# A change to a kernel

A Trainium2 kernel in Tile for eight cores. Each change is traced through the code before it is run; then its result is given, and at the end why.

## The inputs

From the reference program:

~~~python
kernel_name = 'mk_flamingo_gated_d1_seqx_r4_2bcc33'
~~~

The reference program's inputs, by name, type and shape, before any split over the cores:

~~~text
x: bfloat16 [8, 256, 512]
ctx_2048: bfloat16 [8, 256, 512]
mask_Bx1x2048_fk1: bfloat16 [8, 1, 512]
g_xattn: bfloat16 [1]
g_ffn: bfloat16 [1]
L0_xattn_Wq: bfloat16 [256, 256]
L0_xattn_bq: bfloat16 [256]
L0_xattn_Wk: bfloat16 [256, 256]
L0_xattn_bk: bfloat16 [256]
L0_xattn_Wv: bfloat16 [256, 256]
L0_xattn_bv: bfloat16 [256]
L0_ffn_Wr: bfloat16 [32, 512]
L0_ffn_U: bfloat16 [32, 512, 16]
L0_ffn_V: bfloat16 [32, 16, 512]
L0_ffn_attr: bfloat16 [32, 32]
L0_ffn_Wa: bfloat16 [1, 32]
~~~

## The kernel

This version passes the check below.

~~~python
from concourse import bass, mybir
from concourse.libnrt import PhysicalAddress
from concourse.masks import make_identity
from concourse.replica_groups import get_dma_mask_from_physical
import concourse.tile as tile
F32 = mybir.dt.float32
BF16 = mybir.dt.bfloat16
ALU = mybir.AluOpType
ACTF = mybir.ActivationFunctionType
ET = mybir.EngineType
AX = mybir.AxisListType
R8 = ("core_a", "core_b", "hbm")
T = 512
EPS = 1e-5
LIM_K, LIM_Q = 450.0, 200.0
def input_shard_spec():
    return {
        "x": (R8, None, None),
        "ctx_2048": (R8, None, None),
        "mask_Bx1x2048_fk1": (R8, None, None),
    }
def logical_to_phys(logical, node):
    for k in range(128):
        pa = PhysicalAddress.from_phys(k, node_id=node)
        if pa.to_logical() == logical:
            return pa
    raise AssertionError(logical)
def kernel(tc: tile.TileContext, ins: dict, outs: list) -> None:
    nc = tc.nc
    x_d, c_d, m_d = ins["x"], ins["ctx_2048"], ins["mask_Bx1x2048_fk1"]
    out = outs[0]
    V, G, S, P = nc.vector, nc.gpsimd, nc.scalar, nc.tensor
    FG = [(0, 128), (128, 64), (192, 64)]
    with (
        tc.sbuf_pool(name="const", bufs=1) as cp,
        tc.sbuf_pool(name="work", bufs=2) as wp,
        tc.sbuf_pool(name="epool", bufs=16) as ep,
        tc.psum_pool(name="ps_s", bufs=3) as ps_s,
        tc.psum_pool(name="ps_acc", bufs=1) as ps_acc,
        tc.psum_pool(name="ps_w", bufs=1) as ps_w,
    ):
        x_sb = cp.tile([128, 2, T], BF16, name="x_sb")
        ctx_sb = cp.tile([128, 2, T], BF16, name="ctx_sb")
        w_sb = cp.tile([128, 3, 2, 256], BF16, name="w_sb")
        bpad = cp.tile([1, 2, 16, 32], BF16, name="bpad")
        ident = cp.tile([128, 128], BF16, name="ident")
        ones = cp.tile([128, 128], BF16, name="ones")
        wT = cp.tile([128, 2, 2, 16, 32], BF16, name="wT")
        eps_t = cp.tile([128, 1], F32, name="eps_t")
        ones_t = cp.tile([128, 128], BF16, name="ones_t")
        bones = cp.tile([128, 4], BF16, name="bones")
        lim = cp.tile([128, 2], F32, name="lim")
        mhalf = cp.tile([128, 1], F32, name="mhalf")
        mone = cp.tile([128, 4], F32, name="mone")
        bvb = cp.tile([128, 256], BF16, name="bvb")
        msk = cp.tile([128, 4], BF16, name="msk")
        gg = cp.tile([128, 2], BF16, name="gg")
        wr_sb = cp.tile([32, T], BF16, name="wr_sb")
        attr_sb = cp.tile([32, 32], BF16, name="attr_sb")
        wa_sb = cp.tile([32, 1], BF16, name="wa_sb")
        with tc.manual_schedule(engines={ET.DVE, ET.Activation, ET.Pool, ET.SP}):
            nc.sync.dma_start(out=x_sb[:, 0], in_=x_d[0, 0:128, :])
            S.dma_start(out=x_sb[:, 1], in_=x_d[0, 128:256, :])
            V.memset(ones[:], 1.0)
            V.memset(bpad[:], 0.0)
            G.affine_select(ident[:], ones[:], [[-1, 128]], ALU.is_equal, 0.0, base=0, channel_multiplier=1)
            nc.sync.dma_start(out=w_sb[:, 0], in_=ins["L0_xattn_Wk"].rearrange("(a p) c -> p a c", p=128))
            S.dma_start(out=w_sb[:, 1], in_=ins["L0_xattn_Wq"].rearrange("(a p) c -> p a c", p=128))
            nc.sync.dma_start(out=ctx_sb[:], in_=c_d[0].rearrange("(a p) t -> p a t", p=128))
            V.memset(eps_t[:], EPS)
            V.memset(wT[:], 0.0)
            S.dma_start(out=bpad[:, 0, :, 0:16], in_=ins["L0_xattn_bk"].rearrange("(o h d) -> o h d", o=1, d=16))
            S.preload_act_table_set("natural_log_exp_and_others")
            nc.sync.dma_start(out=bpad[:, 1, :, 0:16], in_=ins["L0_xattn_bq"].rearrange("(o h d) -> o h d", o=1, d=16))
            nc.sync.dma_start(out=w_sb[:, 2], in_=ins["L0_xattn_Wv"].rearrange("(a p) c -> p a c", p=128))
            V.memset(bpad[:, 0, :, 16:17], 1.0)
            V.memset(bpad[:, 1, :, 17:18], 999424.0)
            V.memset(ones_t[:], 1.0 / T)
            V.memset(lim[:, 0:1], LIM_K)
            V.memset(lim[:, 1:2], LIM_Q)
            V.memset(mhalf[:], -0.5)
            G.memset(mone[:], -1.0)
            G.dma_start(out=msk[:], in_=m_d[0, 0].rearrange("(p c) -> p c", c=4))
            G.dma_start(out=gg[:, 0:1], in_=ins["g_xattn"].rearrange("(o c) -> o c", o=1).broadcast_to([128, 1]))
            G.dma_start(out=gg[:, 1:2], in_=ins["g_ffn"].rearrange("(o c) -> o c", o=1).broadcast_to([128, 1]))
            G.dma_start(out=bvb[:], in_=ins["L0_xattn_bv"].rearrange("(o c) -> o c", o=1).broadcast_to([128, 256]))
            nc.sync.dma_start(out=wr_sb[:], in_=ins["L0_ffn_Wr"][:, :])
            nc.sync.dma_start(out=attr_sb[:], in_=ins["L0_ffn_attr"][:, :])
            nc.sync.dma_start(out=wa_sb[:], in_=ins["L0_ffn_Wa"].rearrange("o a -> a o"))
        u_sb = cp.tile([128, 32, 64], BF16, name="u_sb")
        v_sb = cp.tile([128, 4, T], BF16, name="v_sb")
        st = cp.tile([128, 2, V.BN_STATS_DIM], F32, name="st")
        mv = cp.tile([128, 2, 2], F32, name="mv")
        rstd = cp.tile([128, 2], F32, name="rstd")
        wvT = cp.tile([128, 2, 256], BF16, name="wvT")
        bias = cp.tile([128, 8], F32, name="bias")
        kT = cp.tile([128, 4, T], BF16, name="kT")
        qT = cp.tile([128, 4, T], BF16, name="qT")
        vaug = cp.tile([128, 4, 16, 17], BF16, name="vaug")
        def w_half(wi, o, pool, tag, act=False):
            pt = pool.tile([128, 2, 128], BF16, name="pt", tag=tag)
            for a in range(2):
                P.transpose(pt[:, a], w_sb[:, wi, o, a * 128 : (a + 1) * 128], ident[:])
            dst = wT[:, wi, :, 8 * o : 8 * o + 8, 0:16]
            src = pt[:].rearrange("p a (h d) -> p a h d", d=16)
            if wi == 0:
                V.tensor_copy(dst, src)
                return
            for a in range(2):
                if act:
                    S.activation(dst[:, a], src[:, a], ACTF.Copy, scale=rstd[:, a : a + 1])
                else:
                    V.tensor_scalar(dst[:, a], src[:, a], rstd[:, a : a + 1], None, ALU.mult)
        def project(i, which, pool, tag, act=False):
            src = ctx_sb if which == 0 else xc
            dst = kT if which == 0 else qT
            pp = pool.tile([128, T], F32, name="pp", tag=tag)
            for a in range(2):
                P.matmul(
                    pp[:],
                    wT[:, which, a].rearrange("p h d -> p (h d)")[:, i * 128 : (i + 1) * 128],
                    src[:, a],
                    start=a == 0,
                    stop=a == 1,
                )
            kq[i, which] = pp
            if act is not None:
                evac_kq(i, which, act)
        kq = {}
        sqk = {}
        okc, okn = {}, {}
        accs = {}
        unopened = set()
        def acc_of(i):
            if i not in accs:
                accs[i] = ps_acc.tile([128, T], F32, name="acc", tag="acc")
                unopened.add(i)
            return accs[i]
        def opens(i):
            if i in unopened:
                unopened.remove(i)
                return True
            return False
        def square(i, which, eng):
            t = cp.tile([128, T], BF16, name=f"sqk{which}{i}")
            src = (kT if which == 0 else qT)[:, i]
            eng.tensor_tensor(t[:], src, src, ALU.mult)
            sqk[i, which] = t
        def check_norms(i0):
            k = i0 // 2
            ch = acc_of(k)[:, 272:336].rearrange("p (w i c j) -> p w i c j", w=2, i=2, c=4)
            for w in range(2):
                for i in range(2):
                    for c in range(4):
                        P.matmul(
                            ch[:, w, i, c],
                            sqk[i0 + i, w][:, c * 128 : (c + 1) * 128],
                            bones[:],
                            start=opens(k),
                            stop=True,
                            skip_group_check=True,
                        )
            mx = cp.tile([128, 2], F32, name=f"mx{i0}")
            V.tensor_reduce(mx[:], ch.rearrange("p w i c j -> p w (i c j)"), AX.X, ALU.max)
            okc[i0] = cp.tile([128, 2], BF16, name=f"okc{i0}")
            V.tensor_tensor(okc[i0][:], mx[:], lim[:], ALU.is_le)
        def count_ok(i0):
            cn = accs[i0 // 2][0:1, 336:337]
            for w in range(2):
                P.matmul(
                    cn, okc[i0][:, w : w + 1], ones[:, 0:1], start=False, stop=w == 1, skip_group_check=True
                )
            okn[i0] = cp.tile([1, 1], mybir.dt.int32, name=f"okn{i0}")
            V.tensor_copy(okn[i0][:], cn)
        def evac_kq(i, which, act):
            pp = kq.pop((i, which))
            dst = kT if which == 0 else qT
            o = dst[:, i].rearrange("k (c p) -> k c p", c=4)
            r = pp[:].rearrange("k (p c) -> k c p", c=4)
            b = bias[:, 4 * which + i : 4 * which + i + 1]
            if act == "split":
                S.activation(o[:, 0:2], r[:, 0:2], ACTF.Identity, bias=b)
                V.tensor_scalar(o[:, 2:4], r[:, 2:4], b, None, ALU.add)
            elif act:
                S.activation(o, r, ACTF.Identity, bias=b)
            else:
                V.tensor_scalar(o, r, b, None, ALU.add)
        def v_weights(pool, tag):
            pt = pool.tile([128, 2, 256], BF16, name="ptv", tag=tag)
            for a in range(2):
                for o in range(2):
                    P.transpose(pt[:, a, o * 128 : (o + 1) * 128], w_sb[:, 2, o, a * 128 : (a + 1) * 128], ident[:])
            V.tensor_copy(wvT[:], pt[:])
        bvm = cp.tile([128, 4, 256], BF16, name="bvm")
        def v_half(h, pool, tag):
            pp = pool.tile([128, 2, 256], F32, name="ppv", tag=tag)
            for c in (2 * h, 2 * h + 1):
                for a in range(2):
                    P.matmul(
                        pp[:, c % 2],
                        ctx_sb[:, a].rearrange("k (p c) -> k c p", c=4)[:, c],
                        wvT[:, a],
                        start=a == 0,
                        stop=a == 1,
                    )
            for c in (2 * h, 2 * h + 1):
                V.scalar_tensor_tensor(
                    vaug[:, c, :, 0:16],
                    pp[:, c % 2].rearrange("p (h d) -> p h d", d=16),
                    msk[:, c : c + 1],
                    bvm[:, c].rearrange("p (h d) -> p h d", d=16),
                    ALU.mult,
                    ALU.add,
                )
        tg = cp.tile([128, 2], F32, name="tg")
        itmg = cp.tile([128, 4], F32, name="itmg")
        tmz = cp.tile([128, 4], F32, name="tmz")
        def gate_exp():
            S.activation(tg[:], gg[:], ACTF.Exp, scale=2.0)
        def gates():
            G.tensor_scalar(tg[:], tg[:], 1.0, None, ALU.add)
            G.tensor_tensor(tg[:], tg[:], mone[:, 0:2], ALU.pow)
            G.tensor_scalar(tg[:], tg[:], -2.0, 1.0, ALU.mult, ALU.add)
            G.tensor_scalar(itmg[:], msk[:], tg[:, 0:1], None, ALU.mult)
            G.tensor_scalar(tmz[:], itmg[:], 0.0, 1e-30, ALU.is_equal, ALU.mult)
            G.tensor_tensor(itmg[:], itmg[:], tmz[:], ALU.add)
            G.tensor_tensor(itmg[:], itmg[:], mone[:], ALU.pow)
        xc = cp.tile([128, 2, T], BF16, name="xc")
        xcT = cp.tile([128, 4, 256], BF16, name="xcT")
        wrr = cp.tile([128, 4, 32], BF16, name="wrr")
        wrT = cp.tile([128, 4, 34], BF16, name="wrT")
        G.memset(wrT[:, :, 32], 1.0 / T)
        G.memset(wrT[:, :, 33], -1.0 / T)
        aw = cp.tile([128, 32], F32, name="aw")
        def prep_x():
            pt = ps_w.tile([128, 2, 4, 128], BF16, name="ptx", tag="w")
            for a in range(2):
                for c in range(4):
                    P.transpose(pt[:, a, c], xc[:, a].rearrange("k (p c) -> k c p", c=4)[:, c], ident[:])
            for a in range(2):
                V.tensor_copy(xcT[:, :, a * 128 : (a + 1) * 128], pt[:, a])
        def prep_router():
            pt = acc_of(0)[:, 340:500].rearrange("p (c s) -> p c s", c=5)
            for c in range(4):
                P.matmul(
                    pt[:, c],
                    wr_sb[:].rearrange("k (p c) -> k c p", c=4)[:, c],
                    ident[0:32, 0:32],
                    start=opens(0),
                    stop=True,
                    skip_group_check=True,
                )
            P.matmul(pt[0:32, 4], attr_sb[:], ident[0:32, 0:32], start=False, stop=True, skip_group_check=True)
            V.tensor_copy(wrr[:], pt[:, 0:4])
            atT = cp.tile([32, 32], BF16, name="atT")
            V.tensor_copy(atT[:], pt[0:32, 4])
            war = cp.tile([32, 128], BF16, name="war")
            V.tensor_copy(war[:], wa_sb[:].broadcast_to([32, 128]))
            router_in.extend([war, atT])
        router_in = []
        def prep_attr():
            war, atT = router_in
            pz = accs[1][:, 340:404].rearrange("p (w s) -> p w s", w=2)
            P.matmul(pz[:, 0], war[:], atT[:], start=False, stop=True, skip_group_check=True)
            for c in range(4):
                P.matmul(pz[:, 1], ones_t[:], wrr[:, c], start=False, stop=c == 3, skip_group_check=True)
            awl = cp.tile([128, 32], F32, name="awl")
            V.tensor_copy(awl[:], pz[:, 0])
            V.tensor_tensor(
                wrT[:, :, 0:32], wrr[:], pz[:, 1].unsqueeze(1).broadcast_to([128, 4, 32]), ALU.subtract
            )
            S.activation(aw[:], awl[:], ACTF.Exp, scale=-1.0)
        def router_gate():
            V.tensor_scalar(aw[:], aw[:], 1.0, None, ALU.add)
            V.reciprocal(aw[:], aw[:])
        uc = cp.tile([128, 4, T], BF16, name="uc")
        um = cp.tile([128, T], BF16, name="um")
        def u_view(c):
            return u_sb[:, :, c * 16 : (c + 1) * 16].rearrange("p s r -> p r s")
        um_ps = []
        def prep_um(half):
            if half == 0:
                um_ps.append(ps_w.tile([128, T], F32, name="pm", tag="w"))
            pm = um_ps[0]
            for c in (2 * half, 2 * half + 1):
                P.matmul(pm[:].rearrange("p (r s) -> p r s", r=16), ones_t[:], u_view(c), start=c == 0, stop=c == 3)
            if half == 1:
                V.tensor_copy(um[:], pm[:])
        def prep_u(c):
            G.tensor_tensor(
                uc[:, c].rearrange("p (r s) -> p r s", r=16),
                u_view(c),
                um[:].rearrange("p (r s) -> p r s", r=16),
                ALU.subtract,
            )
        at_t = [cp.tile([128, 4, n], BF16, name=f"at{g}") for g, (lo, n) in enumerate(FG)]
        x2_t = [cp.tile([128, 4, n], BF16, name=f"x2_{g}") for g, (lo, n) in enumerate(FG)]
        sq_t = [cp.tile([128, 4, n], BF16, name=f"sq{g}") for g, (lo, n) in enumerate(FG)]
        GRP = [(0, 0), (0, 64), (1, 0), (2, 0)]
        lands = [cp.tile([128, 8, T * n // 128], BF16, name=f"land{g}") for g, (lo, n) in enumerate(FG)]
        with tc.collective(
            replica_groups=[list(range(8))], shared_outs=[l[:] for l in lands], sems=3
        ) as cc:
            es = {}
            tail = {}
            def burst(n, hold=False, pre=0, pairs=(0, 1)):
                i, c = divmod(n, 4)
                held = None
                for pair in pairs:
                    sp = ps_s.tile([128, 2, T], F32, name="sp", tag="sp")
                    if pair == pairs[0]:
                        for _ in range(pre):
                            P.matmul(sp[:, 0], ident[:], x_sb[:, 0], start=True, stop=True)
                    for jj in range(2):
                        j = pair * 2 + jj
                        P.matmul(
                            sp[:, jj],
                            kT[32 * j : 32 * j + 32, i, c * 128 : (c + 1) * 128],
                            qT[32 * j : 32 * j + 32, i, :],
                            start=True,
                            stop=True,
                        )
                    e = ep.tile([128, 2, T], BF16, name="e")
                    es[n, pair] = e
                    def act(e=e, sp=sp):
                        S.activation(e[:], sp[:], ACTF.Exp, scale=0.25)
                    if hold and pair == 1:
                        held = act
                    else:
                        act()
                return held
            def pv(n, pair):
                i, c = divmod(n, 4)
                e = es.pop((n, pair))
                av = acc_of(i)[:, 0:272].rearrange("p (c h e) -> p c h e", c=4, h=4)
                for jj in range(2):
                    j = pair * 2 + jj
                    for tcn in range(4):
                        P.matmul(
                            av[:, tcn, j],
                            e[:, jj, tcn * 128 : (tcn + 1) * 128],
                            vaug[:, c, 4 * i + j],
                            start=opens(i),
                            stop=pair == 1 and c == 3 and jj == 1 and tcn == 3,
                            skip_group_check=True,
                        )
            def normalise(i, last):
                g, off = GRP[i]
                av = accs[i][:, 0:272].rearrange("p (c h e) -> p c h e", c=4, h=4)
                at = at_t[g][:, :, off : off + 64]
                r = wp.tile([128, 4, 4], F32, name="r")
                V.scalar_tensor_tensor(
                    r[:], av[:, :, :, 16], 1e-36, itmg[:].unsqueeze(2).broadcast_to([128, 4, 4]), ALU.max, ALU.mult
                )
                V.reciprocal(r[:], r[:])
                V.tensor_tensor(
                    at.rearrange("p c (h d) -> p c h d", d=16),
                    av[:, :, :, 0:16],
                    r[:].unsqueeze(3).broadcast_to([128, 4, 4, 16]),
                    ALU.mult,
                )
                if i >= 2:
                    add_x(i)
            def add_x(i):
                g, off = GRP[i]
                at, x2, sq = (t[:, :, off : off + 64] for t in (at_t[g], x2_t[g], sq_t[g]))
                E = V if i >= 1 else G
                E.tensor_tensor(x2, at, xcT[:, :, 64 * i : 64 * i + 64], ALU.add)
                E = G if i == 0 else V
                E.tensor_tensor(sq, x2, x2, ALU.mult)
            def exact_max(i0):
                mrow = cp.tile([1, 2, T], BF16, name=f"mrow{i0}")
                for i in range(2):
                    nc.sync.dma_start(
                        out=mrow[:, i].rearrange("o (c p) -> o c p", c=4),
                        in_=m_d[0].rearrange("o (p c) -> o c p", c=4),
                    )
                V.tensor_scalar(mrow[:], mrow[:], 1.0, None, ALU.subtract)
                for j in range(4):
                    nc.sync.dma_start(out=kT[32 * j + 17 : 32 * j + 18, i0 : i0 + 2], in_=mrow[:])
                nm = cp.tile([128, 4, 8], BF16, name=f"nm{i0}")
                mxr = cp.tile([128, 1], F32, name=f"mxr{i0}")
                for h in range(8):
                    i, j = i0 + h // 4, h % 4
                    for c in range(4):
                        sp = ps_w.tile([128, T], F32, name="spm", tag="w")
                        P.matmul(
                            sp[:],
                            qT[32 * j : 32 * j + 32, i, c * 128 : (c + 1) * 128],
                            kT[32 * j : 32 * j + 32, i, :],
                            start=True,
                            stop=True,
                        )
                        V.tensor_reduce(mxr[:], sp[:], AX.X, ALU.max)
                        V.tensor_scalar(nm[:, c, h : h + 1], mxr[:], -1.0, None, ALU.mult)
                nt = ps_w.tile([8, 4, 128], BF16, name="nt", tag="w")
                for c in range(4):
                    P.transpose(nt[:, c], nm[:, c], ident[:])
                nms = cp.tile([8, T], BF16, name=f"nms{i0}")
                V.tensor_copy(nms[:], nt[:].rearrange("h c p -> h (c p)"))
                for h in range(8):
                    i, j = i0 + h // 4, h % 4
                    nc.sync.dma_start(out=qT[32 * j + 16 : 32 * j + 17, i], in_=nms[h : h + 1, :])
                for n in range(4 * i0, max(es)[0] + 1):
                    i, c = divmod(n, 4)
                    for pair in range(2):
                        if (n, pair) not in es:
                            continue
                        e = es[n, pair]
                        for jj in range(2):
                            j = pair * 2 + jj
                            sp = ps_w.tile([128, T], F32, name="spr", tag="w")
                            P.matmul(
                                sp[:],
                                kT[32 * j : 32 * j + 32, i, c * 128 : (c + 1) * 128],
                                qT[32 * j : 32 * j + 32, i, :],
                                start=True,
                                stop=True,
                            )
                            sps = wp.tile([128, T], F32, name="sps")
                            V.tensor_copy(sps[:], sp[:])
                            S.activation(e[:, jj], sps[:], ACTF.Exp, scale=0.25)
            def guard(i0):
                assert all((n, pair) in es for n in range(4 * i0, max(es)[0]) for pair in range(2))
                engines = [ET.PE, ET.DVE, ET.Activation, ET.SP]
                ok = nc.values_load(okn[i0][:], engines=engines, min_val=0, max_val=256)
                with tc.If(ok < 256, preferred_fallthrough_block=False):
                    exact_max(i0)
            def ffn(g):
                lo, n = FG[g]
                last = g == 2
                hv = 128 // n
                w = T // hv
                at, x2, sq = at_t[g], x2_t[g], sq_t[g]
                def bank(shape, nm):
                    if last or g == 0 and nm == "y":
                        return ps_s.tile(shape, F32, name=nm, tag="sp")
                    return ps_w.tile(shape, F32, name=nm, tag="w")
                def score(dst, t, rhs, fresh):
                    for c in range(4):
                        for a in range(hv):
                            P.matmul(
                                dst[a * n : a * n + n], t[:, c], rhs(c), start=c == 0 and not fresh, stop=c == 3,
                                skip_group_check=True,
                            )
                def attn_back(dst, start):
                    pw = 128 // hv
                    for a in range(hv):
                        for c in range(4):
                            P.matmul(
                                dst[a * n : a * n + n].rearrange("k (p c) -> k c p", c=4)[:, c],
                                at[:, c],
                                ident[:, a * pw : a * pw + pw],
                                start=start and c == 0,
                                stop=not start and c == 3,
                                skip_group_check=True,
                            )
                def x_back(dst):
                    for a in range(hv):
                        P.matmul(
                            dst[a * n : a * n + n],
                            ident[:, lo % 128 : lo % 128 + n],
                            x_sb[:, lo // 128, a * w : a * w + w],
                            start=True,
                            stop=False,
                            skip_group_check=True,
                        )
                if last:
                    st3 = bank([128, 2, T], "stl")
                    stt, sst = st3[:, 0], st3[:, 1]
                    hub = bank([128, T], "hub")[:]
                else:
                    stt = sst = accs[1 + g][:, 408:443]
                sc, ss = stt[:, 0:34], sst[:, 34:35]
                if last:
                    hu = hub[:, 192:448].rearrange("k (m t) -> k m t", m=4)
                score(sc, x2, lambda c: wrT[:, c], not last)
                score(ss, sq, lambda c: ones_t[:, 0:1], not last)
                if not last:
                    scs = wp.tile([128, 35], F32, name=f"scs{g}")
                    V.tensor_copy(scs[:], stt[:, 0:35])
                    sc, ss = scs[:, 0:34], scs[:, 34:35]
                def hidden(hu, ms=range(4)):
                    for m in ms:
                        for c in range(4):
                            P.matmul(
                                hu[:, m],
                                uc[:, c, m * 128 : (m + 1) * 128],
                                x2[:, c],
                                start=c == 0,
                                stop=c == 3,
                            )
                if last:
                    hidden(hu)
                rs = wp.tile([128, 1], F32, name=f"rs{g}")
                vb = wp.tile([128, 1], F32, name=f"vb{g}")
                m8 = wp.tile([128, 8], F32, name=f"m8{g}")
                if last:
                    mm = wp.tile([128, 2], F32, name=f"mm{g}")
                    V.tensor_copy(mm[:], sc[:, 32:34])
                    V.max(m8[:], sc[:, 0:32])
                    V.tensor_scalar(vb[:], mm[:, 0:1], mm[:, 1:2], EPS, ALU.mult, ALU.add)
                    S.activation(rs[:], ss, ACTF.Ln, bias=vb[:])
                    S.activation(rs[:], rs[:], ACTF.Exp, scale=-0.5)
                else:
                    V.tensor_scalar(vb[:], sc[:, 32:33], sc[:, 33:34], EPS, ALU.mult, ALU.add)
                    V.max(m8[:], sc[:, 0:32])
                    V.tensor_tensor(vb[:], vb[:], ss, ALU.add)
                    G.tensor_tensor(rs[:], vb[:], mhalf[:], ALU.pow)
                sc = sc[:, 0:32]
                d = wp.tile([128, 32], F32, name=f"d{g}")
                V.tensor_scalar(d[:], sc, m8[:, 0:1], None, ALU.subtract)
                if not last:
                    yield
                p = wp.tile([128, 32], F32, name=f"p{g}")
                z = wp.tile([128, 1], F32, name=f"z{g}")
                S.activation(p[:], d[:], ACTF.Exp, scale=rs[:], accum_out=z[:])
                if last:
                    yield
                hus = wp.tile([128, 4, n], BF16, name=f"hus{g}")
                if last:
                    V.tensor_copy(hus[:], hu)
                    gx = hub[:, 448 : 448 + n]
                    xa = ps_acc.tile([128, w], F32, name="xa", tag="acc")[:]
                    x_back(xa)
                    attn_back(xa, False)
                    xs = wp.tile([128, w], F32, name=f"xs{g}")
                    S.copy(xs[:], xa)
                mp = wp.tile([128, 4, 32], BF16, name=f"mp{g}")
                s2 = wp.tile([128, 1], F32, name=f"s2{g}")
                ga = wp.tile([128, 1], F32, name=f"ga{g}")
                junk = wp.tile([128, 32], F32, name=f"junk{g}")
                hg = wp.tile([128, 4, n], BF16, name=f"hg{g}")
                V.scalar_tensor_tensor(
                    mp[:],
                    sc.unsqueeze(1).broadcast_to([128, 4, 32]),
                    m8[:, 1:2],
                    p[:].unsqueeze(1).broadcast_to([128, 4, 32]),
                    ALU.is_ge,
                    ALU.mult,
                    accum_out=s2[:],
                )
                def weigh():
                    V.scalar_tensor_tensor(junk[:], mp[:, 0], 4.0, aw[:], ALU.mult, ALU.mult, accum_out=ga[:])
                    V.scalar_tensor_tensor(rr[:], z[:], 4e-8, s2[:], ALU.mult, ALU.add)
                def expand(src):
                    P.matmul(
                        gx,
                        src[0:n].rearrange("k q s -> k (q s)"),
                        ident[0:n, 0:n],
                        start=True,
                        stop=True,
                        skip_group_check=True,
                    )
                    if last:
                        weigh()
                    V.tensor_tensor(hg[:], gx.unsqueeze(1).broadcast_to([128, 4, n]), hus[:], ALU.mult)
                rr = wp.tile([128, 1], F32, name=f"rr{g}")
                co = wp.tile([128, 1], F32, name=f"co{g}")
                rt = wp.tile([128, 1], F32, name=f"rt{g}")
                if last:
                    expand(mp)
                else:
                    weigh()
                V.reciprocal(rr[:], rr[:])
                V.scalar_tensor_tensor(rt[:], rs[:], tg[:, 1:2], rr[:], ALU.mult, ALU.mult)
                V.scalar_tensor_tensor(co[:], ga[:], 0.8, rr[:], ALU.mult, ALU.mult)
                V.scalar_tensor_tensor(co[:], co[:], 3.6, rt[:], ALU.add, ALU.mult)
                if not last:
                    mpc = wp.tile([128, 4, 32], BF16, name=f"mpc{g}")
                    V.tensor_scalar(mpc[:], mp[:], co[:], None, ALU.mult)
                    yield
                    if g == 0:
                        hu = bank([128, 4, n], "hu")[:]
                        hidden(hu, (0, 1))
                        yield
                        hidden(hu, (2, 3))
                    else:
                        hu = bank([128, 4, n], "hu")[:]
                        hidden(hu)
                    V.tensor_copy(hus[:], hu)
                    yield
                    gx = bank([128, n], "gx")[:]
                    expand(mpc)
                    yield
                y = bank([128, w], "y")[:]
                yo = lands[g][:, 0]
                if not last:
                    x_back(y)
                    attn_back(y, False)
                    yield
                for m in range(4):
                    for a in range(hv):
                        P.matmul(
                            y[a * n : a * n + n],
                            hg[:, m],
                            v_sb[:, m, a * w : a * w + w],
                            start=last and m == 0,
                            stop=m == 3,
                            skip_group_check=True,
                        )
                if last:
                    V.scalar_tensor_tensor(yo, y, co[:], xs[:], ALU.mult, ALU.add)
                else:
                    S.copy(yo, y)
                send(g, yo)
            def send(g, yo):
                lo, n = FG[g]
                hv = 128 // n
                sem = cc.sems[g]
                for arm in tc.SwitchCoreId([ET.Pool, ET.SP], n=128):
                    base = arm.logical - arm.logical % 8
                    rank = arm.logical % 8
                    pas = [logical_to_phys(base + r, arm.node_id_4) for r in range(8)]
                    masks = [get_dma_mask_from_physical(pa.phys, pas[0].phys) for pa in pas]
                    if rank:
                        cc.remote_dma(
                            lands[g][:, rank],
                            yo,
                            remote_sem=sem,
                            pid=pas[0].pnc,
                            routing_id=pas[0].rid,
                            dma_engine_mask=masks[rank],
                        )
                    else:
                        if g == 0:
                            cc.wait_entry_barrier(synchronizes=[l[:] for l in lands])
                        cc.wait_inc(sem, sum(bin(m).count("1") for m in masks[1:]), acquire=[lands[g][:]])
                        store(g, out[0:8, lo : lo + n, :], lands[g][:, 0:8])
            def store(g, dst, src):
                n = FG[g][1]
                if n == 128:
                    nc.sync.dma_start(out=dst.rearrange("b t h -> t b h"), in_=src)
                    return
                for a in range(2):
                    nc.sync.dma_start(
                        out=dst[:, :, a * 256 : a * 256 + 256].rearrange("b t h -> t b h"),
                        in_=src[a * n : a * n + n],
                    )
            with tc.manual_schedule(engines={ET.PE, ET.DVE, ET.Activation, ET.Pool}):
                warm = ps_w.tile([128, T], F32, name="warm", tag="w")
                def warm_up(k):
                    for _ in range(k):
                        P.matmul(warm[:, 0:128], ones[:], ones[:], start=True, stop=True)
                warm_up(26)
                G.memset(u_sb[:, 0, 0:1], 0.0)
                nc.sync.dma_start(out=u_sb[:], in_=ins["L0_ffn_U"].rearrange("s (p c) r -> p s (c r)", c=4))
                for qq in range(4):
                    nc.sync.dma_start(
                        out=v_sb[32 * qq : 32 * qq + 32],
                        in_=ins["L0_ffn_V"].rearrange("s (m q) h -> q s m h", q=4)[qq],
                    )
                V.bn_stats(st[:, 0], x_sb[:, 0])
                V.bn_stats(st[:, 1], x_sb[:, 1])
                for a in range(2):
                    V.bn_aggr(mv[:, a], st[:, a : a + 1])
                S.activation(rstd[:], mv[:, :, 1], ACTF.Ln, bias=eps_t[:])
                S.activation(rstd[:], rstd[:], ACTF.Exp, scale=-0.5)
                w_half(0, 0, ps_s, "sp")
                for a in range(2):
                    V.tensor_scalar(xc[:, a], x_sb[:, a], mv[:, a, 0:1], None, ALU.subtract)
                w_half(1, 0, ps_s, "sp", act=True)
                warm_up(6)
                bps = ps_acc.tile([128, 8], F32, name="bps", tag="acc")
                for w in range(2):
                    for n in range(4):
                        P.matmul(
                            bps[:, 4 * w + n : 4 * w + n + 1],
                            bpad[:, w].rearrange("o h d -> o (h d)")[:, n * 128 : (n + 1) * 128],
                            ones[0:1, 0:1],
                            start=True,
                            stop=True,
                        )
                V.tensor_copy(bias[:], bps[:])
                project(0, 0, ps_s, "sp", act=False)
                project(0, 1, ps_s, "sp", act=True)
                project(1, 0, ps_w, "w")
                gate_exp()
                project(1, 1, ps_acc, "acc")
                for c in range(4):
                    G.tensor_copy(vaug[:, c, :, 16], msk[:, c : c + 1].broadcast_to([128, 16]))
                G.affine_select(bones[:], ones[:, 0:4], [[-32, 4]], ALU.is_ge, 0.0, base=0, channel_multiplier=1)
                G.affine_select(bones[:], bones[:], [[32, 4]], ALU.is_ge, 0.0, base=15, channel_multiplier=-1)
                burst(0)
                v_weights(ps_s, "sp")
                w_half(0, 1, ps_w, "w")
                w_half(1, 1, ps_acc, "acc")
                for c in range(4):
                    V.tensor_scalar(bvm[:, c], bvb[:], msk[:, c : c + 1], None, ALU.mult)
                def vh(h):
                    return lambda: v_half(h, (ps_w, ps_acc)[h], ("w", "acc")[h])
                def dummy(k):
                    wd = ps_w.tile([128, T], F32, name="wd", tag="w")
                    for _ in range(k):
                        P.matmul(wd[:], ident[:], x_sb[:, 0], start=True, stop=True)
                gens = {}
                def step(g):
                    def run():
                        if g not in gens:
                            gens[g] = ffn(g)
                        next(gens[g], None)
                    return run
                def proj(i, w):
                    return lambda: project(i, w, ps_w, "w")
                def u(c):
                    return lambda: prep_u(c)
                def sqr(i, w, eng):
                    return lambda: square(i, w, eng)
                def warm_acc(k):
                    def run():
                        for _ in range(k):
                            P.matmul(
                                accs[max(accs)][:, 408:512], ident[:], x_sb[:, 0, 0:104], start=False, stop=True,
                                skip_group_check=True,
                            )
                    return run
                def um_half(h):
                    return lambda: prep_um(h)
                def norm(i):
                    return lambda: normalise(i, i == 3)
                def ax(i):
                    return lambda: add_x(i)
                def count(i0):
                    return lambda: count_ok(i0)
                def fall(i0):
                    return lambda: guard(i0)
                def norms(i0):
                    return lambda: check_norms(i0)
                def b(n, *pairs):
                    return lambda: burst(n, pairs=pairs or (0, 1))
                def av(n, *pairs):
                    def run():
                        for pair in pairs or (0, 1):
                            pv(n, pair)
                    return run
                def held(n):
                    return lambda: tail.update(held=burst(n, hold=True))
                def release():
                    tail.pop("held")()
                program = [
                    [b(1), vh(0), vh(1), sqr(0, 0, G), sqr(0, 1, G), sqr(1, 0, G), sqr(1, 1, G)],
                    [b(2), proj(2, 0), sqr(2, 0, V), gates],
                    [b(3), norms(0), proj(2, 1), sqr(2, 1, G)],
                    [b(4), count(0), proj(3, 0), sqr(3, 0, V)],
                    [b(5), fall(0)],
                    [b(6), um_half(0), um_half(1), u(0), prep_router, proj(3, 1), sqr(3, 1, V)],
                    [b(7), prep_x, av(0), av(1), av(2)],
                    [b(8), av(3), norm(0), av(4), prep_attr, u(1)],
                    [b(9), av(5), router_gate, ax(0), u(2), u(3), av(6), av(7), norm(1), ax(1)],
                    [b(10), norms(2)],
                    [b(11), count(2), step(0), fall(2), step(0)],
                    [b(12), step(0), av(8), av(9)],
                    [b(13), av(10), av(11), norm(2)],
                    [b(14), step(0), step(1)],
                    [b(15), step(0), step(1), step(0), step(0), av(12), av(13), step(1), av(14), av(15), norm(3)],
                    [step(1), step(2), step(1), step(1), step(2)],
                ]
                for slot in program:
                    for f in slot:
                        f()
~~~

## The check

Each version is built for the chip and then run in the instruction-level simulator with its race detector on. The run must end, and the outputs must be finite and agree with the reference within bounds. A version can fail by a data race, a semaphore race, a deadlock, NaN or inf, wrong values, a read of memory that it has not written, or a refusal by the build. The simulator fills memory that was never written with NaN and refuses most reads of bytes that still belong to an earlier tile. Tile gives a tile its slot at its first write; tiles of one tag take their slots in the order in which the code first writes them, while other ready work may be reordered; a deadlock over slots is found when the kernel is built.

## Change 1, to the kernel above

~~~diff
--- before.py
+++ after.py
@@ -741,11 +741,11 @@
                     [b(1), vh(0), vh(1), sqr(0, 0, G), sqr(0, 1, G), sqr(1, 0, G), sqr(1, 1, G)],
                     [b(2), proj(2, 0), sqr(2, 0, V), gates],
                     [b(3), norms(0), proj(2, 1), sqr(2, 1, G)],
-                    [b(4), count(0), proj(3, 0), sqr(3, 0, V)],
-                    [b(5), fall(0)],
-                    [b(6), um_half(0), um_half(1), u(0), prep_router, proj(3, 1), sqr(3, 1, V)],
-                    [b(7), prep_x, av(0), av(1), av(2)],
-                    [b(8), av(3), norm(0), av(4), prep_attr, u(1)],
+                    [b(4), count(0), um_half(0), um_half(1)],
+                    [b(5), fall(0), u(0)],
+                    [b(6), prep_router, prep_x, av(0), av(1), av(2)],
+                    [b(7), proj(3, 0), sqr(3, 0, G), av(3), norm(0)],
+                    [b(8), proj(3, 1), sqr(3, 1, V), av(4), prep_attr, u(1)],
                     [b(9), av(5), router_gate, ax(0), u(2), u(3), av(6), av(7), norm(1), ax(1)],
                     [b(10), norms(2)],
                     [b(11), count(2), step(0), fall(2), step(0)],
~~~

### Trace

1. Diff, in order.
   - Slot 4 keeps `b(4), count(0)`. It loses `proj(3, 0), sqr(3, 0, V)` and gains both `um_half` calls (tag "w", `um`, `u_sb`).
   - Slot 5 gains `u(0)` behind `fall(0)` (Pool, `uc`).
   - Slot 6 becomes `prep_router, prep_x, av(0), av(1), av(2)` (acc of head group 0, tag "w", `xcT`).
   - Slot 7 becomes `proj(3, 0), sqr(3, 0, G), av(3), norm(0)`; that square moves from VectorE to GpSimd.
   - Slot 8 becomes `proj(3, 1), sqr(3, 1, V), av(4), prep_attr, u(1)`.

2. Is `u_sb` there for the earlier `um_half`? `G.memset(u_sb[:, 0, 0:1], 0.0)` stands early on Pool, and the DMA into `u_sb[:]` follows before the program list. `prep_um` reads `u_view(c)` and `ones_t`, both written earlier in the code. The matmul waits for the load, and for its data the load waits only for that memset. No part of the load depends on slot 4, so this can cost time but forms no cycle.

3. Tag "w" has one slot. The new first-write order is: `proj(2,0)`, `proj(2,1)`, `pm`, the tiles inside the conditional, `ptx`, `proj(3,0)`, `proj(3,1)`. Is any tile used after its successor's first write?
   - `pm` is written for c=0,1 by half 0 and c=2,3 by half 1 with no "w" tile between. `V.tensor_copy(um[:], pm[:])` ends it before `fall(0)`.
   - `ptx` is 2·4·128 bf16 = 2048 bytes, one bank. Two copies read it before slot 7.
   - Each projection is evacuated at once, because `act` is False rather than None.
   - The VectorE order matches the PE order, so no slot wait points backwards.

4. Does the guard still hold? At `fall(0)`, `max(es)[0]` is 5, and n=0..4 with both pairs are present because the first pop is `av(0)` in slot 6. `exact_max(0)` touches `kT` and `qT` at i=0,1 only, while the projections moved past it write i=3. Later readers of `e` come after it. For `fall(2)`, the maximum is 11 and the range 8..10 is unpopped, since `av(8)` is in slot 12.

5. `u(0)` follows a conditional whose engine list omits Pool. Does it read anything the branch writes? `prep_u(0)` reads `u_sb` and `um`, neither of which `exact_max` names. `um` comes from a VectorE copy before the branch, which Pool awaits as an ordinary dependency.

6. Acc bank of group 0. `norms(0)` in slot 3 takes the only `opens(0)`, so its first matmul clears the bank's bits. `count(0)` then uses column 336, `prep_router` columns 340:500, and av columns 0:272. All are disjoint and start with bits clear, so each first write overwrites, as the Trainium skill's PSUM page states for matmuls without `first_mm`. `prep_router`'s VectorE reads share the bank with the PE writes of `av(0)`; same-tile accesses in one bank by two different engines are serialized. VectorE's router copies precede everything it would need from `av`.

7. The turnover from acc 0 to acc 1: `norm(0)` in slot 7 is the last access of `accs[0]`. The first write of `accs[1]` is `av(4)` in slot 8. `prep_attr` takes `accs[1]` after `av(4)`, so the key exists and the bits are open. `router_in` was filled in slot 6. No call touches `accs[0]` after slot 7.

8. The `e` slots: 16, two per burst. Bursts 0..7 fill 16. Releases begin in slot 6 with three bursts, earlier than `b(8)`, which reuses the first slots. PE order puts `av(0)` before `b(8)`, so the wait of the exp is served.

9. `sqr(3, 0, G)`: `eng.tensor_tensor(t[:], src, src, ALU.mult)` reads `kT[:, 3]` and writes bf16 SBUF. GpSimd may not touch PSUM, per the skill, and neither operand is there. `kT[:, 3]` is written by the VectorE evacuation just before. Pool neighbours are `u(0)` and `u(1)`, which share no bytes with it. The result is read by `norms(2)` in slot 10, which needs `sqk` for (2,0), (2,1), (3,0), (3,1). These come in slots 2, 3, 7 and 8.

10. Consumers of group 3: `b(12)` reads `kT[:, 3]` and `qT[:, 3]`, done by slot 8. `b(8)` reads i=2, done by slot 3. `ax(0)` in slot 9 needs `xcT` from slot 6. `step(0)` in slot 11 finds `uc` and `wrT` traced earlier. No read precedes its writer.

11. Weighing: nothing found fails. The same tiles are allocated, so space is unchanged. The riskiest access is `prep_um`'s earlier use of the single "w" slot and `u_sb`, closed by `V.tensor_copy(um[:], pm[:])` ahead of `fall(0)` and by the load traced before the list. The forecast is a pass, with the residual risk in how the branch is synchronized.

Verdict before the run: it passes the check (chance of passing: 90 in 100).

### Result

The version passed the check.

## Why change 1 passed

A near version deadlocked:

~~~text
concourse.bass_interp.DeadlockException: Deadlock detected!
Tile spm_463 (needed by I-452, BassTileConditionalBlock from kernel.py::427) is waiting for a slot of tag 'w' of pool 'ps_w' (bufs=1); all of that tag's slots are held by pm_426.
If the tiles on a line above must be live at the same time, raise bufs= for their tag or give some of them another tag.
Core 0, ins I-727, InstMatmult from kernel.py::316 deadlocked waiting for instruction I-602, InstDMACopy from kernel.py::403 to complete in instruction I-727
Core 0, ins I-727, InstMatmult from kernel.py::316 deadlocked waiting for instruction I-457, InstDMACopy from kernel.py::380 to complete in instruction I-727
[cut]
~~~

From that version to this one:

~~~diff
--- before.py
+++ after.py
@@ -742,8 +742,8 @@
                     [b(2), proj(2, 0), sqr(2, 0, V), gates],
                     [b(3), norms(0), proj(2, 1), sqr(2, 1, G)],
-                    [b(4), count(0), um_half(0)],
-                    [b(5), fall(0)],
-                    [b(6), um_half(1), u(0), prep_router, av(0), proj(3, 0), sqr(3, 0, V)],
-                    [b(7), prep_x, av(1), av(2), av(3), norm(0)],
+                    [b(4), count(0), um_half(0), um_half(1)],
+                    [b(5), fall(0), u(0)],
+                    [b(6), prep_router, prep_x, av(0), av(1), av(2)],
+                    [b(7), proj(3, 0), sqr(3, 0, G), av(3), norm(0)],
                     [b(8), proj(3, 1), sqr(3, 1, V), av(4), prep_attr, u(1)],
                     [b(9), av(5), router_gate, ax(0), u(2), u(3), av(6), av(7), norm(1), ax(1)],
~~~

The easiest place to break was the single slot of tag "w" (`ps_w`, `bufs=1`) across the conditional that `fall(0)` builds. `exact_max` allocates `spm`, `nt` and `spr` under that tag, and the conditional is scheduled as one unit. Any "w" tile first written before it must therefore have had its last access before it too. Here `um_half(0), um_half(1)` both stand in slot 4. The second half ends with `V.tensor_copy(um[:], pm[:])`, so `pm` can be released before `fall(0)` in the next slot.

The near version wrote `um_half(0)` in slot 4, then `fall(0)`, and put `um_half(1)` in slot 6. `pm` was opened before the block, but its c=2,3 matmuls and its copy came after it. The message says so: `spm_463`, needed by the `BassTileConditionalBlock` I-452, waits for a slot of tag 'w' while all are held by `pm_426`. PE, DVE and Activation are manually scheduled, so the second half likely could not be moved ahead of the block: a cycle. Moving `um_half(1)` into slot 4 removes it. The rule that decides, that a tile keeps its slot until its last access, comes from the message with the code.

The trace in hindsight. The forecast was right. Step 3 decided it: it listed "the tiles inside the conditional" among the first writes of "w" and closed the hazard with the copy that "ends it before `fall(0)`", which is what the near version lacked.

Step 10 holds on recount: `qT[:, 2]` is projected by `proj(2, 1)` in slot 3, and `kT[:, 3]` and `qT[:, 3]` are projected in slots 7 and 8. Two statements are inexact, without effect on the verdict. The first-write order of step 3 is only a part: it leaves out the "w" tiles written before the program list and that of `vh(0)` in slot 1, and the "w" tiles of `fall(2)` and `ffn` after `proj(3, 1)`. Step 4 speaks of "the projections moved past it", but only `proj(3, 0)` crossed `fall(0)`; `proj(3, 1)` already stood after it.

The counts hold: 16 `e` slots filled by bursts 0 to 7, `ptx` 2048 bytes, guards over 0 to 4 and 8 to 10. The pass settles the doubt in step 11 about the branch for the simulator only, and there only for the path that the run took; the chip was not run.

To carry over. When work is moved around a Tile conditional whose body allocates from a one-slot tag, check that every tile of that tag first written before the block also has its last access before it.
